# DLRM tower: seven 1000-row tables looked up by float32r one-hot matmuls instead of gathers, with transposes moved between the layers and z, h1, h2 buffers reduced

A Trainium2 kernel in raw Bass, reviewed for correctness before it was run.

## The reference

~~~python
import numpy as np
import jax
import jax.numpy as jnp
def _softmax(x, axis=-1):
    return jax.nn.softmax(x, axis=axis)
def _gelu(x):
    return jax.nn.gelu(x, approximate=True)
def _silu(x):
    return jax.nn.silu(x)
def _sigmoid(x):
    return jax.nn.sigmoid(x)
def _layernorm(x, axis=-1, eps=1e-05):
    m = jnp.mean(x, axis=axis, keepdims=True)
    v = jnp.var(x, axis=axis, keepdims=True)
    return (x - m) / jnp.sqrt(v + eps)
def _scatter_add(tgt, idx, src, axis=0):
    return tgt.at[idx].add(src)
def _segment_sum(src, seg, n):
    return jax.ops.segment_sum(src, seg, n)
kernel_name = 'mk_dlrm_tower_d1_rec_r8_ef52c9'
def setup_inputs(seed: int=0):
    np.random.seed(seed)
    _w = jnp.asarray
    def _rec_inputs():
        import jax
        import jax.numpy as jnp
        _tk = jax.random.key(seed)
        ids = jnp.stack([jax.random.randint(jax.random.fold_in(_tk, 200 + f), (512,), 0, v, jnp.int32) for f, v in enumerate([1250, 12500, 12500, 1250, 125000, 12500, 1250, 1250, 1000, 1000, 1000, 12500, 1000, 12500, 12500, 12500, 1250, 1250, 12500, 1250, 1000, 1000, 1000, 1250, 1250, 1000])], axis=1)
        tbl_0 = 0.05 * jax.random.normal(jax.random.fold_in(_tk, 500 + 0), (1250, 128), jnp.float32)
        tbl_1 = 0.05 * jax.random.normal(jax.random.fold_in(_tk, 500 + 1), (12500, 128), jnp.float32)
        tbl_2 = 0.05 * jax.random.normal(jax.random.fold_in(_tk, 500 + 2), (12500, 128), jnp.float32)
        tbl_3 = 0.05 * jax.random.normal(jax.random.fold_in(_tk, 500 + 3), (1250, 128), jnp.float32)
        tbl_4 = 0.05 * jax.random.normal(jax.random.fold_in(_tk, 500 + 4), (125000, 128), jnp.float32)
        tbl_5 = 0.05 * jax.random.normal(jax.random.fold_in(_tk, 500 + 5), (12500, 128), jnp.float32)
        tbl_6 = 0.05 * jax.random.normal(jax.random.fold_in(_tk, 500 + 6), (1250, 128), jnp.float32)
        tbl_7 = 0.05 * jax.random.normal(jax.random.fold_in(_tk, 500 + 7), (1250, 128), jnp.float32)
        tbl_8 = 0.05 * jax.random.normal(jax.random.fold_in(_tk, 500 + 8), (1000, 128), jnp.float32)
        tbl_9 = 0.05 * jax.random.normal(jax.random.fold_in(_tk, 500 + 9), (1000, 128), jnp.float32)
        tbl_10 = 0.05 * jax.random.normal(jax.random.fold_in(_tk, 500 + 10), (1000, 128), jnp.float32)
        tbl_11 = 0.05 * jax.random.normal(jax.random.fold_in(_tk, 500 + 11), (12500, 128), jnp.float32)
        tbl_12 = 0.05 * jax.random.normal(jax.random.fold_in(_tk, 500 + 12), (1000, 128), jnp.float32)
        tbl_13 = 0.05 * jax.random.normal(jax.random.fold_in(_tk, 500 + 13), (12500, 128), jnp.float32)
        tbl_14 = 0.05 * jax.random.normal(jax.random.fold_in(_tk, 500 + 14), (12500, 128), jnp.float32)
        tbl_15 = 0.05 * jax.random.normal(jax.random.fold_in(_tk, 500 + 15), (12500, 128), jnp.float32)
        tbl_16 = 0.05 * jax.random.normal(jax.random.fold_in(_tk, 500 + 16), (1250, 128), jnp.float32)
        tbl_17 = 0.05 * jax.random.normal(jax.random.fold_in(_tk, 500 + 17), (1250, 128), jnp.float32)
        tbl_18 = 0.05 * jax.random.normal(jax.random.fold_in(_tk, 500 + 18), (12500, 128), jnp.float32)
        tbl_19 = 0.05 * jax.random.normal(jax.random.fold_in(_tk, 500 + 19), (1250, 128), jnp.float32)
        tbl_20 = 0.05 * jax.random.normal(jax.random.fold_in(_tk, 500 + 20), (1000, 128), jnp.float32)
        tbl_21 = 0.05 * jax.random.normal(jax.random.fold_in(_tk, 500 + 21), (1000, 128), jnp.float32)
        tbl_22 = 0.05 * jax.random.normal(jax.random.fold_in(_tk, 500 + 22), (1000, 128), jnp.float32)
        tbl_23 = 0.05 * jax.random.normal(jax.random.fold_in(_tk, 500 + 23), (1250, 128), jnp.float32)
        tbl_24 = 0.05 * jax.random.normal(jax.random.fold_in(_tk, 500 + 24), (1250, 128), jnp.float32)
        tbl_25 = 0.05 * jax.random.normal(jax.random.fold_in(_tk, 500 + 25), (1000, 128), jnp.float32)
        _rk = jax.random.fold_in(_tk, 7)
        r_dense_x = -0.000514642 + 1.00011 * jax.random.normal(jax.random.fold_in(_rk, 101), (512, 128), jnp.float32)
        W_top1 = 0.0456912 * jax.random.normal(jax.random.fold_in(_tk, 801), (479, 512), jnp.float32)
        W_top2 = 0.0441942 * jax.random.normal(jax.random.fold_in(_tk, 802), (512, 256), jnp.float32)
        W_top3 = 0.0625 * jax.random.normal(jax.random.fold_in(_tk, 803), (256, 1), jnp.float32)
        b_top1 = jnp.zeros((512,), jnp.float32)
        b_top2 = jnp.zeros((256,), jnp.float32)
        return (r_dense_x, ids, tbl_0, tbl_1, tbl_2, tbl_3, tbl_4, tbl_5, tbl_6, tbl_7, tbl_8, tbl_9, tbl_10, tbl_11, tbl_12, tbl_13, tbl_14, tbl_15, tbl_16, tbl_17, tbl_18, tbl_19, tbl_20, tbl_21, tbl_22, tbl_23, tbl_24, tbl_25, W_top1, b_top1, W_top2, b_top2, W_top3)
    r_dense_x, ids, tbl_0, tbl_1, tbl_2, tbl_3, tbl_4, tbl_5, tbl_6, tbl_7, tbl_8, tbl_9, tbl_10, tbl_11, tbl_12, tbl_13, tbl_14, tbl_15, tbl_16, tbl_17, tbl_18, tbl_19, tbl_20, tbl_21, tbl_22, tbl_23, tbl_24, tbl_25, W_top1, b_top1, W_top2, b_top2, W_top3 = _rec_inputs()
    def _L0_rec_setup():
        import jax, jax.numpy as jnp
        import numpy as np
        F = 26
        D = 128
        B = 2048
        _TRIU_I, _TRIU_J = np.triu_indices(F + 1, k=1)
        _TRIU_I = jnp.asarray(_TRIU_I)
        _TRIU_J = jnp.asarray(_TRIU_J)
        key = jax.random.key(seed)
        k1, k2 = jax.random.split(key)
        sparse_x = jax.random.normal(k1, (B, F, D), dtype=jnp.float32)
        dense_x = jax.random.normal(k2, (B, D), dtype=jnp.float32)
        return {'sparse_x': sparse_x, 'dense_x': dense_x}
    _L0_rec_all = _L0_rec_setup()
    _L0_rec_in = {k: v for k, v in _L0_rec_all.items() if k in ()}
    del _L0_rec_all
    return {'r_dense_x': r_dense_x, 'ids': ids, 'tbl_0': tbl_0, 'tbl_1': tbl_1, 'tbl_2': tbl_2, 'tbl_3': tbl_3, 'tbl_4': tbl_4, 'tbl_5': tbl_5, 'tbl_6': tbl_6, 'tbl_7': tbl_7, 'tbl_8': tbl_8, 'tbl_9': tbl_9, 'tbl_10': tbl_10, 'tbl_11': tbl_11, 'tbl_12': tbl_12, 'tbl_13': tbl_13, 'tbl_14': tbl_14, 'tbl_15': tbl_15, 'tbl_16': tbl_16, 'tbl_17': tbl_17, 'tbl_18': tbl_18, 'tbl_19': tbl_19, 'tbl_20': tbl_20, 'tbl_21': tbl_21, 'tbl_22': tbl_22, 'tbl_23': tbl_23, 'tbl_24': tbl_24, 'tbl_25': tbl_25, 'W_top1': W_top1, 'b_top1': b_top1, 'W_top2': W_top2, 'b_top2': b_top2, 'W_top3': W_top3}
def reference(r_dense_x, ids, tbl_0, tbl_1, tbl_2, tbl_3, tbl_4, tbl_5, tbl_6, tbl_7, tbl_8, tbl_9, tbl_10, tbl_11, tbl_12, tbl_13, tbl_14, tbl_15, tbl_16, tbl_17, tbl_18, tbl_19, tbl_20, tbl_21, tbl_22, tbl_23, tbl_24, tbl_25, W_top1, b_top1, W_top2, b_top2, W_top3):
    import jax
    import jax.numpy as jnp
    def _L0_rec_ref(sparse_x, dense_x):
        import jax, jax.numpy as jnp
        import numpy as np
        F = 26
        D = 128
        B = 2048
        _TRIU_I, _TRIU_J = np.triu_indices(F + 1, k=1)
        _TRIU_I = jnp.asarray(_TRIU_I)
        _TRIU_J = jnp.asarray(_TRIU_J)
        combined = jnp.concatenate([sparse_x, dense_x[:, None, :]], axis=1)
        interact = jnp.einsum('bfd,bgd->bfg', combined, combined)
        return interact[:, _TRIU_I, _TRIU_J]
    e = jnp.stack([tbl_0[ids[:, 0]], tbl_1[ids[:, 1]], tbl_2[ids[:, 2]], tbl_3[ids[:, 3]], tbl_4[ids[:, 4]], tbl_5[ids[:, 5]], tbl_6[ids[:, 6]], tbl_7[ids[:, 7]], tbl_8[ids[:, 8]], tbl_9[ids[:, 9]], tbl_10[ids[:, 10]], tbl_11[ids[:, 11]], tbl_12[ids[:, 12]], tbl_13[ids[:, 13]], tbl_14[ids[:, 14]], tbl_15[ids[:, 15]], tbl_16[ids[:, 16]], tbl_17[ids[:, 17]], tbl_18[ids[:, 18]], tbl_19[ids[:, 19]], tbl_20[ids[:, 20]], tbl_21[ids[:, 21]], tbl_22[ids[:, 22]], tbl_23[ids[:, 23]], tbl_24[ids[:, 24]], tbl_25[ids[:, 25]]], axis=1)
    z = _L0_rec_ref(e, r_dense_x)
    z = z.reshape(z.shape[0], -1)
    h = jnp.concatenate([z, r_dense_x], axis=1)
    h = jnp.maximum(h @ W_top1 + b_top1, 0.0)
    h = jnp.maximum(h @ W_top2 + b_top2, 0.0)
    y = h @ W_top3
    return y
_drawn_inputs = setup_inputs
def setup_inputs(seed=0):
    import zlib
    import numpy as np
    out = dict(_drawn_inputs(seed))
    spreads = {'b_top1': (0.0, 0.1), 'b_top2': (0.0, 0.1)}
    factors = {}
    for name, (base, spread) in spreads.items():
        noise = np.random.default_rng([zlib.crc32(name.encode()), seed]).standard_normal(out[name].shape)
        drawn = base * np.exp(spread * noise) if base else spread * noise
        out[name] = jnp.asarray(drawn.astype(out[name].dtype))
    for name, factor in factors.items():
        out[name] = (out[name] * factor).astype(out[name].dtype)
    return out
~~~

## The kernel before

This version passed the check below.

~~~python
from contextlib import ExitStack
import concourse.bass as bass
from concourse import mybir
F32 = mybir.dt.float32
I32 = mybir.dt.int32
ALU = mybir.AluOpType
ACT = mybir.ActivationFunctionType
P = 128
D = 128
BATCH = 512
TABLES = 26
VECTORS = TABLES + 1
DENSE = TABLES
TILES = BATCH // P
QUADS = 4
ROWS = P // QUADS
PER = 7
COLS = QUADS * PER
GROUP = QUADS
GROUPS = P // GROUP
BANK = 512
GPB = BANK // (GROUP * COLS)
UNIT_BANKS = 2
GPU = GPB * UNIT_BANKS
UNITS = GROUPS // GPU
CHUNK = BANK // P
CHUNKS = -(-VECTORS // CHUNK)
H1, H2 = 512, 256
N1, N2 = H1 // P, H2 // P
def pair_row(i, j):
    i, j = min(i, j), max(i, j)
    return i * VECTORS - i * (i + 1) // 2 + j - i - 1
def build(nc, r_dense_x, ids, tables, w1_pairs, w1_dense, w2, w3, b1, b2, out):
    with ExitStack() as ctx:
        def sb(name, shape, dt=F32):
            return ctx.enter_context(nc.sbuf_tensor(name, shape, dt))
        def psum(name, shape):
            return ctx.enter_context(nc.psum_tensor(name, shape, F32))
        def sem(name):
            return ctx.enter_context(nc.semaphore(name))
        ids_sb = sb("ids_sb", [P, TILES, TABLES], I32)
        rows = sb("rows", [P, TILES, VECTORS, D])
        xt = sb("xt", [P, BATCH, ROWS])
        z = sb("z", [P, TILES, PER, P])
        w1p_sb = sb("w1p_sb", [P, PER, H1])
        w1d_sb = sb("w1d_sb", [P, H1])
        w2_sb = sb("w2_sb", [P, N1, H2])
        w3_sb = sb("w3_sb", [P, N2])
        b1_sb = sb("b1_sb", [P, N1])
        b2_sb = sb("b2_sb", [P, N2])
        h1 = sb("h1", [P, 2, N1, P])
        h2 = sb("h2", [P, 2, N2, P])
        y = sb("y", [1, BATCH])
        ident = sb("ident", [P, P])
        ps_t = psum("ps_t", [P, 2, BANK])
        ps_g = psum("ps_g", [P, 2, UNIT_BANKS, BANK])
        ps_m = psum("ps_m", [P, 2, BANK])
        ids_landed = sem("ids_landed")
        dense_landed = sem("dense_landed")
        w1_landed = sem("w1_landed")
        w23_landed = sem("w23_landed")
        biases_landed = sem("biases_landed")
        rows_landed = [[sem(f"rows_landed_{t}_{c}") for c in range(CHUNKS)] for t in range(TILES)]
        ident_zeroed = sem("ident_zeroed")
        ident_ready = sem("ident_ready")
        pads_zeroed = sem("pads_zeroed")
        transposed = sem("transposed")
        xt_dve = sem("xt_dve")
        xt_act = sem("xt_act")
        gram_done = sem("gram_done")
        z_dve = sem("z_dve")
        z_act = sem("z_act")
        l1_done = sem("l1_done")
        h1_dve = sem("h1_dve")
        h1_act = sem("h1_act")
        l2_done = sem("l2_done")
        h2_act = sem("h2_act")
        l3_done = sem("l3_done")
        y_dve = sem("y_dve")
        y_stored = sem("y_stored")
        def chunk_slots(c):
            return range(c * CHUNK, min((c + 1) * CHUNK, VECTORS))
        def chunks_before(t, parity):
            return len([k for k in range(t * CHUNKS) if k % 2 == parity])
        def move_chunk(copy, k):
            t, c = divmod(k, CHUNKS)
            s = chunk_slots(c)
            src = ps_t[:, k % 2, 0:len(s) * P].rearrange("d (s b) -> d b s", b=P)
            return copy(xt[:, t * P:(t + 1) * P, s.start:s.stop], src)
        def move_gram(copy, n, quads):
            t, u = divmod(n, UNITS)
            for q in quads:
                for r in range(QUADS):
                    src = ps_g[ROWS * q:ROWS * (q + 1), n % 2, :, 0:GPB * GROUP * COLS].rearrange(
                        "p k (g m) -> p k g m", g=GPB)[:, :, :, q * COLS + r * PER:q * COLS + (r + 1) * PER]
                    lo = q * GROUPS + u * GPU
                    dst = z[ROWS * r:ROWS * (r + 1), t, :, lo:lo + GPU].rearrange("p c (k g) -> p k g c", k=UNIT_BANKS)
                    last = copy(dst, src)
            return last
        block = ctx.enter_context(nc.Block())
        @block.sync
        def _(sp):
            sp.dma_start(ids_sb[:], ids.rearrange("(t p) f -> p t f", p=P)).then_inc(ids_landed, 16)
            sp.dma_start(rows[:, :, DENSE, :], r_dense_x.rearrange("(t p) d -> p t d", p=P)).then_inc(dense_landed, 16)
            sp.dma_start(w1d_sb[:], w1_dense).then_inc(w1_landed, 16)
            sp.dma_start(w1p_sb[:], w1_pairs).then_inc(w1_landed, 16)
            sp.dma_start(w2_sb[:], w2.rearrange("(k p) n -> p k n", p=P)).then_inc(w23_landed, 16)
            sp.dma_start(w3_sb[:], w3).then_inc(w23_landed, 16)
            sp.dma_start(b1_sb[:], b1).then_inc(biases_landed, 16)
            sp.dma_start(b2_sb[:], b2).then_inc(biases_landed, 16)
            sp.wait_ge(y_dve, TILES)
            sp.dma_start(out, y[:]).then_inc(y_stored, 16)
            sp.wait_ge(y_stored, 16)
        @block.gpsimd
        def _(pool):
            pool.memset(ident[:], 0.0).then_inc(ident_zeroed, 1)
            pool.wait_ge(ident_zeroed, 1)
            pool.affine_select(out=ident[:], in_=ident[:], compare_op=ALU.not_equal, fill=1.0, base=0,
                               pattern=[[-1, P]], channel_multiplier=1).then_inc(ident_ready, 1)
            pool.wait_ge(ids_landed, 16)
            for t in range(TILES):
                for c in range(CHUNKS):
                    for f in chunk_slots(c):
                        if f != DENSE:
                            pool.indirect_dma_start(
                                out=rows[:, t, f, :], out_offset=None, in_=tables[f],
                                in_offset=bass.IndirectOffsetOnAxis(ap=ids_sb[:, t, f:f + 1], axis=0),
                            ).then_inc(rows_landed[t][c], 16)
        @block.tensor
        def _(pe):
            pe.wait_ge(ident_ready, 1)
            for t in range(TILES):
                for c in range(CHUNKS):
                    k = t * CHUNKS + c
                    s = chunk_slots(c)
                    pe.wait_ge(rows_landed[t][c], 16 * len([f for f in s if f != DENSE]))
                    if DENSE in s:
                        pe.wait_ge(dense_landed, 16)
                    if k >= 2:
                        pe.wait_ge(xt_act if k % 2 else xt_dve, k // 2)
                    for i, f in enumerate(s):
                        last = pe.transpose(ps_t[:, k % 2, i * P:(i + 1) * P], rows[:, t, f, :], ident[:])
                    last.then_inc(transposed, 1)
                pe.wait_ge(pads_zeroed, 1)
                pe.wait_ge(xt_dve, chunks_before(t + 1, 0))
                pe.wait_ge(xt_act, chunks_before(t + 1, 1))
                for u in range(UNITS):
                    n = t * UNITS + u
                    if n >= 2:
                        pe.wait_ge(z_dve, n - 1)
                        pe.wait_ge(z_act, n - 1)
                    for g in range(GPU):
                        b = t * P + (u * GPU + g) * GROUP
                        at = (g % GPB) * GROUP * COLS
                        last = pe.matmul(ps_g[:, n % 2, g // GPB, at:at + GROUP * COLS],
                                         xt[:, b:b + GROUP, :], xt[:, b:b + GROUP, 0:COLS], start=True, stop=True)
                    last.then_inc(gram_done, 1)
                if t == 0:
                    pe.wait_ge(w1_landed, 32)
                if t >= 1:
                    pe.wait_ge(h2_act, t)
                    pe.wait_ge(y_dve, t)
                pe.wait_ge(z_dve, (t + 1) * UNITS)
                pe.wait_ge(z_act, (t + 1) * UNITS)
                dense = xt[:, t * P:(t + 1) * P, DENSE].rearrange("d (g q) -> d q g", q=GROUP)
                for n in range(N1):
                    dst = ps_m[:, n // 2, (n % 2) * P:(n % 2 + 1) * P]
                    pe.matmul(dst, w1d_sb[:, n * P:(n + 1) * P], dense, start=True, stop=False)
                    for c in range(PER):
                        last = pe.matmul(dst, w1p_sb[:, c, n * P:(n + 1) * P], z[:, t, c, :],
                                         start=False, stop=(c == PER - 1))
                    if n % 2:
                        last.then_inc(l1_done, 1)
                if t == 0:
                    pe.wait_ge(w23_landed, 32)
                pe.wait_ge(h1_dve, t + 1)
                pe.wait_ge(h1_act, t + 1)
                for m in range(N2):
                    for n in range(N1):
                        last = pe.matmul(ps_m[:, 0, m * P:(m + 1) * P], w2_sb[:, n, m * P:(m + 1) * P],
                                         h1[:, t % 2, n, :], start=(n == 0), stop=(n == N1 - 1))
                last.then_inc(l2_done, 1)
                pe.wait_ge(h2_act, t + 1)
                for m in range(N2):
                    last = pe.matmul(ps_m[0:1, 1, 0:P], w3_sb[:, m:m + 1], h2[:, t % 2, m, :],
                                     start=(m == 0), stop=(m == N2 - 1))
                last.then_inc(l3_done, 1)
        @block.vector
        def _(dve):
            dve.memset(xt[:, :, VECTORS:ROWS], 0.0).then_inc(pads_zeroed, 1)
            for t in range(TILES):
                for k in range(t * CHUNKS, (t + 1) * CHUNKS):
                    if k % 2 == 0:
                        dve.wait_ge(transposed, k + 1)
                        move_chunk(dve.tensor_copy, k).then_inc(xt_dve, 1)
                for n in range(t * UNITS, (t + 1) * UNITS):
                    dve.wait_ge(gram_done, n + 1)
                    move_gram(dve.tensor_copy, n, (0, 1)).then_inc(z_dve, 1)
                if t == 0:
                    dve.wait_ge(biases_landed, 32)
                dve.wait_ge(l1_done, 2 * t + 1)
                for n in range(N1 // 2):
                    last = dve.tensor_scalar(h1[:, t % 2, n, :], ps_m[:, 0, n * P:(n + 1) * P],
                                             b1_sb[:, n:n + 1], 0.0, ALU.add, ALU.max)
                last.then_inc(h1_dve, 1)
                dve.wait_ge(l3_done, t + 1)
                dve.tensor_copy(y[0:1, t * P:(t + 1) * P].rearrange("p (g q) -> p q g", q=GROUP),
                                ps_m[0:1, 1, 0:P].rearrange("p (q g) -> p q g", q=GROUP)).then_inc(y_dve, 1)
        @block.scalar
        def _(act):
            for t in range(TILES):
                for k in range(t * CHUNKS, (t + 1) * CHUNKS):
                    if k % 2 == 1:
                        act.wait_ge(transposed, k + 1)
                        move_chunk(act.copy, k).then_inc(xt_act, 1)
                for n in range(t * UNITS, (t + 1) * UNITS):
                    act.wait_ge(gram_done, n + 1)
                    move_gram(act.copy, n, (2, 3)).then_inc(z_act, 1)
                if t == 0:
                    act.wait_ge(biases_landed, 32)
                act.wait_ge(l1_done, 2 * t + 2)
                for n in range(N1 // 2, N1):
                    last = act.activation(h1[:, t % 2, n, :], ps_m[:, 1, (n % 2) * P:(n % 2 + 1) * P],
                                          ACT.Relu, bias=b1_sb[:, n:n + 1])
                last.then_inc(h1_act, 1)
                act.wait_ge(l2_done, t + 1)
                for m in range(N2):
                    last = act.activation(h2[:, t % 2, m, :], ps_m[:, 0, m * P:(m + 1) * P],
                                          ACT.Relu, bias=b2_sb[:, m:m + 1])
                last.then_inc(h2_act, 1)
def kernel(**inputs):
    import numpy as np
    import concourse.bacc as bacc
    from concourse.bass_utils import run_bass_kernel_spmd
    w1 = np.asarray(inputs["W_top1"])
    pairs = VECTORS * (VECTORS - 1) // 2
    w1_pairs = np.zeros((P, PER, H1), w1.dtype)
    for column in range(VECTORS):
        for i in range(column + 1, VECTORS):
            w1_pairs[ROWS * (column // PER) + i, column % PER] = w1[pair_row(column, i)]
    arrays = {
        "r_dense_x": np.asarray(inputs["r_dense_x"]),
        "ids": np.asarray(inputs["ids"]),
        **{f"tbl_{f}": np.asarray(inputs[f"tbl_{f}"]) for f in range(TABLES)},
        "w1_pairs": w1_pairs,
        "w1_dense": w1[pairs:],
        "w2": np.asarray(inputs["W_top2"]),
        "w3": np.asarray(inputs["W_top3"]).reshape(N2, P).T,
        "b1": np.asarray(inputs["b_top1"]).reshape(N1, P).T,
        "b2": np.asarray(inputs["b_top2"]).reshape(N2, P).T,
    }
    arrays = {f"{name}_dram": np.ascontiguousarray(a) for name, a in arrays.items()}
    nc = bacc.Bacc("TRN2", target_bir_lowering=False, num_devices=1)
    aps = {name: nc.dram_tensor(name, a.shape, mybir.dt.from_np(a.dtype), kind="ExternalInput").ap()
           for name, a in arrays.items()}
    out = nc.dram_tensor("out_dram", (1, BATCH), F32, kind="ExternalOutput").ap()
    build(nc, aps["r_dense_x_dram"], aps["ids_dram"], [aps[f"tbl_{f}_dram"] for f in range(TABLES)],
          aps["w1_pairs_dram"], aps["w1_dense_dram"], aps["w2_dram"], aps["w3_dram"],
          aps["b1_dram"], aps["b2_dram"], out)
    result = run_bass_kernel_spmd(nc, [arrays], core_ids=[0])
    return result.results[0]["out_dram"].reshape(BATCH, 1)
~~~

## The change

Seven of the eight 1000-row tables leave the indirect-DMA gather and are read whole into SBUF. TensorE spreads each table's ids over 125 partitions. VectorE and ScalarE turn them into one-hot rows, and sixteen float32r matmuls over a hi/lo split of the table write the looked-up vectors straight into the transposed layout. Slots are reordered as gathered, dense, hot, and the rows of W_top1 are permuted to match. Transposes of the next batch tile are slotted between the gram and MLP steps so that TensorE stays fed while the remaining gathers land.

~~~diff
--- before.py
+++ after.py
@@ -1,17 +1,26 @@
 from contextlib import ExitStack
 import concourse.bass as bass
 from concourse import mybir
 F32 = mybir.dt.float32
+F32R = mybir.dt.float32r
 I32 = mybir.dt.int32
 ALU = mybir.AluOpType
 ACT = mybir.ActivationFunctionType
 P = 128
 D = 128
 BATCH = 512
 TABLES = 26
 VECTORS = TABLES + 1
-DENSE = TABLES
+HOT_ROWS = 1000
+HOT = 7
+HOT_CHUNKS = 8
+HOT_P = HOT_ROWS // HOT_CHUNKS
+HOT_DVE = 5
+HOT_ACT = HOT_CHUNKS - HOT_DVE
+HOT_ORDER = (0, 1, 5, 2, 3, 6, 4, 7)
+GATHERED = TABLES - HOT
+DENSE = GATHERED
 TILES = BATCH // P
 QUADS = 4
 ROWS = P // QUADS
 PER = 7
@@ -23,40 +32,65 @@
 UNIT_BANKS = 2
 GPU = GPB * UNIT_BANKS
 UNITS = GROUPS // GPU
 CHUNK = BANK // P
-CHUNKS = -(-VECTORS // CHUNK)
+CHUNKS = -(-(GATHERED + 1) // CHUNK)
 H1, H2 = 512, 256
 N1, N2 = H1 // P, H2 // P
 def pair_row(i, j):
     i, j = min(i, j), max(i, j)
     return i * VECTORS - i * (i + 1) // 2 + j - i - 1
-def build(nc, r_dense_x, ids, tables, w1_pairs, w1_dense, w2, w3, b1, b2, out):
+def slot_tables(row_counts):
+    hot = [f for f, rows in enumerate(row_counts) if rows == HOT_ROWS][:HOT]
+    return [f for f in range(TABLES) if f not in hot], hot
+def build(nc, r_dense_x, ids, hot_ids, codes, gathered_tables, hot_tables, w1_pairs, w1_dense, w2, w3, b1, b2, out):
     with ExitStack() as ctx:
         def sb(name, shape, dt=F32):
             return ctx.enter_context(nc.sbuf_tensor(name, shape, dt))
         def psum(name, shape):
             return ctx.enter_context(nc.psum_tensor(name, shape, F32))
         def sem(name):
             return ctx.enter_context(nc.semaphore(name))
-        ids_sb = sb("ids_sb", [P, TILES, TABLES], I32)
-        rows = sb("rows", [P, TILES, VECTORS, D])
+        ids_sb = sb("ids_sb", [P, TILES, GATHERED], I32)
+        hot_ids_sb = sb("hot_ids_sb", [HOT, BATCH], I32)
+        hot_ids_r = sb("hot_ids_r", [HOT, BATCH], F32R)
+        select = sb("select", [HOT, HOT, HOT_P], F32R)
+        codes_sb = sb("codes_sb", [HOT_P, 2, HOT_CHUNKS])
+        table = sb("table", [HOT_P, 2, HOT_CHUNKS * D])
+        hi = sb("hi", [HOT_P, 2, HOT_CHUNKS * D], F32R)
+        lo = sb("lo", [HOT_P, 2, HOT_CHUNKS * D], F32R)
+        onehot = sb("onehot", [HOT_P, 2, HOT_CHUNKS, BATCH], F32R)
+        distance = sb("distance", [HOT_P, HOT_ACT, BATCH])
+        rows = sb("rows", [P, TILES, GATHERED + 1, D])
         xt = sb("xt", [P, BATCH, ROWS])
-        z = sb("z", [P, TILES, PER, P])
+        z = sb("z", [P, 2, PER, P])
         w1p_sb = sb("w1p_sb", [P, PER, H1])
         w1d_sb = sb("w1d_sb", [P, H1])
         w2_sb = sb("w2_sb", [P, N1, H2])
         w3_sb = sb("w3_sb", [P, N2])
         b1_sb = sb("b1_sb", [P, N1])
         b2_sb = sb("b2_sb", [P, N2])
-        h1 = sb("h1", [P, 2, N1, P])
-        h2 = sb("h2", [P, 2, N2, P])
+        h1 = sb("h1", [P, N1, P])
+        h2 = sb("h2", [P, N2, P])
         y = sb("y", [1, BATCH])
         ident = sb("ident", [P, P])
         ps_t = psum("ps_t", [P, 2, BANK])
         ps_g = psum("ps_g", [P, 2, UNIT_BANKS, BANK])
         ps_m = psum("ps_m", [P, 2, BANK])
         ids_landed = sem("ids_landed")
+        hot_ids_landed = sem("hot_ids_landed")
+        codes_landed = sem("codes_landed")
+        table_landed = [sem(f"table_landed_{i}") for i in range(2)]
+        hot_ids_ready = sem("hot_ids_ready")
+        select_ready = sem("select_ready")
+        hi_ready = sem("hi_ready")
+        lo_ready = sem("lo_ready")
+        ids_spread = sem("ids_spread")
+        hot_dve = sem("hot_dve")
+        hot_act = sem("hot_act")
+        distances = sem("distances")
+        looked_up = sem("looked_up")
+        xt_hot = sem("xt_hot")
         dense_landed = sem("dense_landed")
         w1_landed = sem("w1_landed")
         w23_landed = sem("w23_landed")
         biases_landed = sem("biases_landed")
@@ -78,9 +112,9 @@
         l3_done = sem("l3_done")
         y_dve = sem("y_dve")
         y_stored = sem("y_stored")
         def chunk_slots(c):
-            return range(c * CHUNK, min((c + 1) * CHUNK, VECTORS))
+            return range(c * CHUNK, min((c + 1) * CHUNK, GATHERED + 1))
         def chunks_before(t, parity):
             return len([k for k in range(t * CHUNKS) if k % 2 == parity])
         def move_chunk(copy, k):
             t, c = divmod(k, CHUNKS)
@@ -93,16 +127,31 @@
                 for r in range(QUADS):
                     src = ps_g[ROWS * q:ROWS * (q + 1), n % 2, :, 0:GPB * GROUP * COLS].rearrange(
                         "p k (g m) -> p k g m", g=GPB)[:, :, :, q * COLS + r * PER:q * COLS + (r + 1) * PER]
                     lo = q * GROUPS + u * GPU
-                    dst = z[ROWS * r:ROWS * (r + 1), t, :, lo:lo + GPU].rearrange("p c (k g) -> p k g c", k=UNIT_BANKS)
+                    dst = z[ROWS * r:ROWS * (r + 1), t % 2, :, lo:lo + GPU].rearrange("p c (k g) -> p k g c", k=UNIT_BANKS)
                     last = copy(dst, src)
             return last
+        def transposes_after(t, step):
+            chunks = [k for k in range((t + 1) * CHUNKS, min((t + 2) * CHUNKS, TILES * CHUNKS)) if k >= HOT]
+            cut = {"gram": (None, -2), "layer 1": (-2, -1), "layer 2": (-1, None)}[step]
+            return chunks[slice(*cut)]
         block = ctx.enter_context(nc.Block())
         @block.sync
         def _(sp):
-            sp.dma_start(ids_sb[:], ids.rearrange("(t p) f -> p t f", p=P)).then_inc(ids_landed, 16)
+            def load_table(i):
+                src = hot_tables[i].rearrange("(p c) d -> p (c d)", c=HOT_CHUNKS)
+                if i >= 2:
+                    sp.wait_ge(lo_ready, i - 1)
+                whole = HOT_P // 16 * 16
+                sp.dma_start(table[0:whole, i % 2, :], src[0:whole]).then_inc(table_landed[i % 2], 16)
+                sp.dma_start(table[whole:HOT_P, i % 2, :], src[whole:HOT_P]).then_inc(table_landed[i % 2], 16)
+            sp.dma_start(hot_ids_sb[:], hot_ids).then_inc(hot_ids_landed, 16)
+            load_table(0)
+            load_table(1)
             sp.dma_start(rows[:, :, DENSE, :], r_dense_x.rearrange("(t p) d -> p t d", p=P)).then_inc(dense_landed, 16)
+            for i in range(2, HOT):
+                load_table(i)
             sp.dma_start(w1d_sb[:], w1_dense).then_inc(w1_landed, 16)
             sp.dma_start(w1p_sb[:], w1_pairs).then_inc(w1_landed, 16)
             sp.dma_start(w2_sb[:], w2.rearrange("(k p) n -> p k n", p=P)).then_inc(w23_landed, 16)
             sp.dma_start(w3_sb[:], w3).then_inc(w23_landed, 16)
@@ -122,27 +171,56 @@
                 for c in range(CHUNKS):
                     for f in chunk_slots(c):
                         if f != DENSE:
                             pool.indirect_dma_start(
-                                out=rows[:, t, f, :], out_offset=None, in_=tables[f],
+                                out=rows[:, t, f, :], out_offset=None, in_=gathered_tables[f],
                                 in_offset=bass.IndirectOffsetOnAxis(ap=ids_sb[:, t, f:f + 1], axis=0),
                             ).then_inc(rows_landed[t][c], 16)
         @block.tensor
         def _(pe):
+            def spread_ids(i):
+                for e in range(2):
+                    last = pe.matmul(ps_g[0:HOT_P, e, i % 2, :], select[:, i, :], hot_ids_r[:], start=True, stop=True)
+                last.then_inc(ids_spread, 1)
+            def look_up(i):
+                pe.wait_ge(hi_ready, i + 1)
+                pe.wait_ge(lo_ready, i + 1)
+                if i >= 2:
+                    pe.wait_ge(xt_hot, i - 1)
+                for c in HOT_ORDER:
+                    if c < HOT_DVE:
+                        pe.wait_ge(hot_dve, i * HOT_DVE + c + 1)
+                    else:
+                        pe.wait_ge(hot_act, i * HOT_ACT + c - HOT_DVE + 1)
+                    for half in (hi, lo):
+                        last = pe.matmul(ps_m[:, i % 2, :], half[:, i % 2, c * D:(c + 1) * D], onehot[:, i % 2, c, :],
+                                         start=(c == HOT_ORDER[0] and half is hi),
+                                         stop=(c == HOT_ORDER[-1] and half is lo))
+                last.then_inc(looked_up, 1)
+            def transpose_chunk(k):
+                t, c = divmod(k, CHUNKS)
+                s = chunk_slots(c)
+                pe.wait_ge(rows_landed[t][c], 16 * len([f for f in s if f != DENSE]))
+                if DENSE in s:
+                    pe.wait_ge(dense_landed, 16)
+                if k >= 2:
+                    pe.wait_ge(xt_act if k % 2 else xt_dve, k // 2)
+                for i, f in enumerate(s):
+                    last = pe.transpose(ps_t[:, k % 2, i * P:(i + 1) * P], rows[:, t, f, :], ident[:])
+                last.then_inc(transposed, 1)
+            pe.wait_ge(hot_ids_ready, 1)
+            pe.wait_ge(select_ready, 1)
+            spread_ids(0)
+            spread_ids(1)
             pe.wait_ge(ident_ready, 1)
+            for i in range(HOT):
+                look_up(i)
+                if i + 2 < HOT:
+                    spread_ids(i + 2)
+                transpose_chunk(i)
             for t in range(TILES):
-                for c in range(CHUNKS):
-                    k = t * CHUNKS + c
-                    s = chunk_slots(c)
-                    pe.wait_ge(rows_landed[t][c], 16 * len([f for f in s if f != DENSE]))
-                    if DENSE in s:
-                        pe.wait_ge(dense_landed, 16)
-                    if k >= 2:
-                        pe.wait_ge(xt_act if k % 2 else xt_dve, k // 2)
-                    for i, f in enumerate(s):
-                        last = pe.transpose(ps_t[:, k % 2, i * P:(i + 1) * P], rows[:, t, f, :], ident[:])
-                    last.then_inc(transposed, 1)
-                pe.wait_ge(pads_zeroed, 1)
+                pe.wait_ge(pads_zeroed, 1 + t // 2)
+                pe.wait_ge(xt_hot, HOT)
                 pe.wait_ge(xt_dve, chunks_before(t + 1, 0))
                 pe.wait_ge(xt_act, chunks_before(t + 1, 1))
                 for u in range(UNITS):
                     n = t * UNITS + u
@@ -154,8 +232,10 @@
                         at = (g % GPB) * GROUP * COLS
                         last = pe.matmul(ps_g[:, n % 2, g // GPB, at:at + GROUP * COLS],
                                          xt[:, b:b + GROUP, :], xt[:, b:b + GROUP, 0:COLS], start=True, stop=True)
                     last.then_inc(gram_done, 1)
+                for k in transposes_after(t, "gram"):
+                    transpose_chunk(k)
                 if t == 0:
                     pe.wait_ge(w1_landed, 32)
                 if t >= 1:
                     pe.wait_ge(h2_act, t)
@@ -166,82 +246,159 @@
                 for n in range(N1):
                     dst = ps_m[:, n // 2, (n % 2) * P:(n % 2 + 1) * P]
                     pe.matmul(dst, w1d_sb[:, n * P:(n + 1) * P], dense, start=True, stop=False)
                     for c in range(PER):
-                        last = pe.matmul(dst, w1p_sb[:, c, n * P:(n + 1) * P], z[:, t, c, :],
+                        last = pe.matmul(dst, w1p_sb[:, c, n * P:(n + 1) * P], z[:, t % 2, c, :],
                                          start=False, stop=(c == PER - 1))
                     if n % 2:
                         last.then_inc(l1_done, 1)
+                for k in transposes_after(t, "layer 1"):
+                    transpose_chunk(k)
                 if t == 0:
                     pe.wait_ge(w23_landed, 32)
                 pe.wait_ge(h1_dve, t + 1)
                 pe.wait_ge(h1_act, t + 1)
                 for m in range(N2):
                     for n in range(N1):
                         last = pe.matmul(ps_m[:, 0, m * P:(m + 1) * P], w2_sb[:, n, m * P:(m + 1) * P],
-                                         h1[:, t % 2, n, :], start=(n == 0), stop=(n == N1 - 1))
+                                         h1[:, n, :], start=(n == 0), stop=(n == N1 - 1))
                 last.then_inc(l2_done, 1)
+                for k in transposes_after(t, "layer 2"):
+                    transpose_chunk(k)
                 pe.wait_ge(h2_act, t + 1)
                 for m in range(N2):
-                    last = pe.matmul(ps_m[0:1, 1, 0:P], w3_sb[:, m:m + 1], h2[:, t % 2, m, :],
+                    last = pe.matmul(ps_m[0:1, 1, 0:P], w3_sb[:, m:m + 1], h2[:, m, :],
                                      start=(m == 0), stop=(m == N2 - 1))
                 last.then_inc(l3_done, 1)
         @block.vector
         def _(dve):
-            dve.memset(xt[:, :, VECTORS:ROWS], 0.0).then_inc(pads_zeroed, 1)
-            for t in range(TILES):
-                for k in range(t * CHUNKS, (t + 1) * CHUNKS):
+            def move_chunks(chunks):
+                for k in chunks:
                     if k % 2 == 0:
                         dve.wait_ge(transposed, k + 1)
                         move_chunk(dve.tensor_copy, k).then_inc(xt_dve, 1)
+            def cut_lo(i):
+                dve.wait_ge(hi_ready, i + 1)
+                if i >= 2:
+                    dve.wait_ge(looked_up, i - 1)
+                dve.tensor_tensor(lo[:, i % 2, :], table[:, i % 2, :], hi[:, i % 2, :].bitcast(F32),
+                                  ALU.subtract).then_inc(lo_ready, 1)
+            half = BATCH // 2
+            dve.memset(xt[:, 0:half, VECTORS:ROWS], 0.0).then_inc(pads_zeroed, 1)
+            dve.wait_ge(ident_ready, 1)
+            dve.tensor_copy(select[:], ident[0:HOT, 0:HOT, None].broadcast_to([HOT, HOT, HOT_P])).then_inc(select_ready, 1)
+            dve.wait_ge(hot_ids_landed, 16)
+            dve.tensor_copy(hot_ids_r[:], hot_ids_sb[:]).then_inc(hot_ids_ready, 1)
+            dve.wait_ge(codes_landed, 16)
+            for i in range(HOT):
+                dve.wait_ge(ids_spread, i + 1)
+                if i >= 2:
+                    dve.wait_ge(looked_up, i - 1)
+                for c in range(HOT_DVE):
+                    if i == 0 and c == 2:
+                        cut_lo(0)
+                    dve.tensor_scalar(onehot[:, i % 2, c, :], ps_g[0:HOT_P, 0, i % 2, :], codes_sb[:, 0, c:c + 1],
+                                      None, ALU.is_equal).then_inc(hot_dve, 1)
+                if i + 1 < HOT:
+                    cut_lo(i + 1)
+                move_chunks(range(i - 1, i) if i else ())
+            dve.memset(xt[:, half:BATCH, VECTORS:ROWS], 0.0).then_inc(pads_zeroed, 1)
+            move_chunks(range(HOT - 1, HOT))
+            for t in range(TILES):
                 for n in range(t * UNITS, (t + 1) * UNITS):
                     dve.wait_ge(gram_done, n + 1)
                     move_gram(dve.tensor_copy, n, (0, 1)).then_inc(z_dve, 1)
+                move_chunks(transposes_after(t, "gram"))
                 if t == 0:
                     dve.wait_ge(biases_landed, 32)
                 dve.wait_ge(l1_done, 2 * t + 1)
                 for n in range(N1 // 2):
-                    last = dve.tensor_scalar(h1[:, t % 2, n, :], ps_m[:, 0, n * P:(n + 1) * P],
+                    last = dve.tensor_scalar(h1[:, n, :], ps_m[:, 0, n * P:(n + 1) * P],
                                              b1_sb[:, n:n + 1], 0.0, ALU.add, ALU.max)
                 last.then_inc(h1_dve, 1)
+                move_chunks(transposes_after(t, "layer 1"))
+                move_chunks(transposes_after(t, "layer 2"))
                 dve.wait_ge(l3_done, t + 1)
                 dve.tensor_copy(y[0:1, t * P:(t + 1) * P].rearrange("p (g q) -> p q g", q=GROUP),
                                 ps_m[0:1, 1, 0:P].rearrange("p (q g) -> p q g", q=GROUP)).then_inc(y_dve, 1)
         @block.scalar
         def _(act):
-            for t in range(TILES):
-                for k in range(t * CHUNKS, (t + 1) * CHUNKS):
+            def move_chunks(chunks):
+                for k in chunks:
                     if k % 2 == 1:
                         act.wait_ge(transposed, k + 1)
                         move_chunk(act.copy, k).then_inc(xt_act, 1)
+            def cut_hi(i):
+                act.wait_ge(table_landed[i % 2], 32 * (i // 2 + 1))
+                if i >= 2:
+                    act.wait_ge(looked_up, i - 1)
+                act.copy(hi[:, i % 2, :], table[:, i % 2, :]).then_inc(hi_ready, 1)
+            def move_hot(i):
+                act.wait_ge(looked_up, i + 1)
+                act.copy(xt[:, :, DENSE + 1 + i], ps_m[:, i % 2, :]).then_inc(xt_hot, 1)
+            act.dma_start(ids_sb[:], ids).then_inc(ids_landed, 16)
+            act.dma_start(codes_sb[:], codes).then_inc(codes_landed, 16)
+            cut_hi(0)
+            act.wait_ge(codes_landed, 16)
+            for i in range(HOT):
+                act.wait_ge(ids_spread, i + 1)
+                if i >= 2:
+                    act.wait_ge(looked_up, i - 1)
+                for c in range(HOT_ACT):
+                    act.activation(distance[:, c, :], ps_g[0:HOT_P, 1, i % 2, :], ACT.Abs,
+                                   bias=codes_sb[:, 1, HOT_DVE + c:HOT_DVE + c + 1]).then_inc(distances, 1)
+                    if c >= 1:
+                        act.wait_ge(distances, i * HOT_ACT + c)
+                        act.activation(onehot[:, i % 2, HOT_DVE + c - 1, :], distance[:, c - 1, :], ACT.Relu,
+                                       scale=-1.0, bias=1.0).then_inc(hot_act, 1)
+                act.wait_ge(distances, (i + 1) * HOT_ACT)
+                act.activation(onehot[:, i % 2, HOT_CHUNKS - 1, :], distance[:, HOT_ACT - 1, :], ACT.Relu,
+                               scale=-1.0, bias=1.0).then_inc(hot_act, 1)
+                if i >= 1:
+                    move_hot(i - 1)
+                if i + 1 < HOT:
+                    cut_hi(i + 1)
+                move_chunks(range(i - 1, i) if i else ())
+            move_hot(HOT - 1)
+            move_chunks(range(HOT - 1, HOT))
+            for t in range(TILES):
                 for n in range(t * UNITS, (t + 1) * UNITS):
                     act.wait_ge(gram_done, n + 1)
                     move_gram(act.copy, n, (2, 3)).then_inc(z_act, 1)
+                move_chunks(transposes_after(t, "gram"))
                 if t == 0:
                     act.wait_ge(biases_landed, 32)
                 act.wait_ge(l1_done, 2 * t + 2)
                 for n in range(N1 // 2, N1):
-                    last = act.activation(h1[:, t % 2, n, :], ps_m[:, 1, (n % 2) * P:(n % 2 + 1) * P],
+                    last = act.activation(h1[:, n, :], ps_m[:, 1, (n % 2) * P:(n % 2 + 1) * P],
                                           ACT.Relu, bias=b1_sb[:, n:n + 1])
                 last.then_inc(h1_act, 1)
+                move_chunks(transposes_after(t, "layer 1"))
                 act.wait_ge(l2_done, t + 1)
                 for m in range(N2):
-                    last = act.activation(h2[:, t % 2, m, :], ps_m[:, 0, m * P:(m + 1) * P],
+                    last = act.activation(h2[:, m, :], ps_m[:, 0, m * P:(m + 1) * P],
                                           ACT.Relu, bias=b2_sb[:, m:m + 1])
                 last.then_inc(h2_act, 1)
+                move_chunks(transposes_after(t, "layer 2"))
 def kernel(**inputs):
     import numpy as np
     import concourse.bacc as bacc
     from concourse.bass_utils import run_bass_kernel_spmd
+    gathered, hot = slot_tables([inputs[f"tbl_{f}"].shape[0] for f in range(TABLES)])
+    vector_of_slot = gathered + [TABLES] + hot
+    ids = np.asarray(inputs["ids"])
     w1 = np.asarray(inputs["W_top1"])
     pairs = VECTORS * (VECTORS - 1) // 2
     w1_pairs = np.zeros((P, PER, H1), w1.dtype)
     for column in range(VECTORS):
         for i in range(column + 1, VECTORS):
-            w1_pairs[ROWS * (column // PER) + i, column % PER] = w1[pair_row(column, i)]
+            w1_pairs[ROWS * (column // PER) + i, column % PER] = w1[pair_row(vector_of_slot[column], vector_of_slot[i])]
+    row_numbers = np.arange(HOT_ROWS, dtype=np.float32).reshape(HOT_P, HOT_CHUNKS)
     arrays = {
         "r_dense_x": np.asarray(inputs["r_dense_x"]),
-        "ids": np.asarray(inputs["ids"]),
+        "ids": ids[:, gathered].reshape(TILES, P, GATHERED).transpose(1, 0, 2),
+        "hot_ids": ids[:, hot].T,
+        "codes": np.stack([row_numbers, -row_numbers], axis=1),
         **{f"tbl_{f}": np.asarray(inputs[f"tbl_{f}"]) for f in range(TABLES)},
         "w1_pairs": w1_pairs,
         "w1_dense": w1[pairs:],
         "w2": np.asarray(inputs["W_top2"]),
@@ -253,9 +410,10 @@
     nc = bacc.Bacc("TRN2", target_bir_lowering=False, num_devices=1)
     aps = {name: nc.dram_tensor(name, a.shape, mybir.dt.from_np(a.dtype), kind="ExternalInput").ap()
            for name, a in arrays.items()}
     out = nc.dram_tensor("out_dram", (1, BATCH), F32, kind="ExternalOutput").ap()
-    build(nc, aps["r_dense_x_dram"], aps["ids_dram"], [aps[f"tbl_{f}_dram"] for f in range(TABLES)],
+    build(nc, aps["r_dense_x_dram"], aps["ids_dram"], aps["hot_ids_dram"], aps["codes_dram"],
+          [aps[f"tbl_{f}_dram"] for f in gathered], [aps[f"tbl_{f}_dram"] for f in hot],
           aps["w1_pairs_dram"], aps["w1_dense_dram"], aps["w2_dram"], aps["w3_dram"],
           aps["b1_dram"], aps["b2_dram"], out)
     result = run_bass_kernel_spmd(nc, [arrays], core_ids=[0])
     return result.results[0]["out_dram"].reshape(BATCH, 1)
~~~

## The check

The check is the build for the chip, then a run in the instruction-level simulator with its race detector on. The run must end, and the outputs must be finite and agree with the reference within bounds. The ways it can end:

A. it passes
B. a data race: two accesses to the same memory (SBUF, PSUM or DRAM) that nothing orders, a PSUM bank conflict among them
C. a semaphore race: a wait that different increments can meet, or an increment or clear that is not ordered with a wait and can change what the wait sees
D. deadlock or hang: instructions wait on each other for ever, whether the build finds the cycle, the simulator stops, or the run times out
E. NaN or inf turns up in an output or on the way
F. wrong values: finite, but they differ from the reference by more than the check allows
G. a read of memory that was never written or still holds another tile's data, or an access out of bounds
H. the build refuses the kernel: no space, an operand or instruction that the hardware rules do not allow, or a check of the builder such as low-precision accumulation
I. the chip stops the program with an error

## The review, before the run

**Space.** The SBUF tensors sum to about 211,260 bytes per partition; `xt` 65,536, `rows` 40,960 and `onehot` 32,768 are the largest. The SBUF page of the Trainium skill gives 224 KiB less 16 KiB of descriptor scratch, which is about 208 KiB. It fits with about 1.4 KiB spare after padding. PSUM stays at 2+4+2 = 8 banks.

**table / hi / lo.** Each table lands by two DMAs of 16, and `act.wait_ge(table_landed[i % 2], 32 * (i // 2 + 1))` needs both. Load i waits `lo_ready, i - 1`. `cut_lo(i-2)` itself waited on `hi_ready`, so both readers of the slot are done. No later load can add to a semaphore that is still being waited on. `cut_hi(i)` and `cut_lo(i)` wait `looked_up, i - 1`, which is `look_up(i-2)`, the last reader of the slot.

**onehot.** Writers on both engines wait `looked_up, i - 1`. TensorE waits `i * HOT_DVE + c + 1` or `i * HOT_ACT + c - HOT_DVE + 1`. Increments are 5 and 3 per table, so the counts match.

**ps_g as id spread.** `spread_ids(i + 2)` follows `look_up(i)`, which has waited for all eight one-hots of table i. VectorE reads bank e=0 and ScalarE bank e=1, so they share no bank. The first gram units follow `look_up(6)`, so every id read is over.

**ps_m.** `look_up(i)` waits `xt_hot, i - 1`. Only the first of its sixteen matmuls has `start`, and nothing else writes that bank meanwhile. Layer 1 comes after `pe.wait_ge(xt_hot, HOT)`.

**Transposes.** CHUNKS is 5. Chunks 0–6 go in the lookup loop, then 7/8/9, 10–12/13/14 and 15–17/18/19. All engines walk the same lists. `k // 2` is the right count for chunk k-2 in either parity; for example k=12 needs xt_dve 6, which covers chunks 0 to 10. No cycle appears: chunk k-2 is always moved earlier than the point where its mover needs chunk k.

**Smaller buffers.** `z[:, t % 2]` is rewritten two tiles later, after `l1_done`, `h1_act` and `l3_done` have ordered the old reads. `h1` is rewritten by VectorE after `l3_done` of the previous tile and by ScalarE after `l2_done`. `h2` is rewritten after `l2_done` of this tile, which follows `y_dve` of the previous one.

**Pads.** Half 0 covers tiles 0 and 1, and `1 + t // 2` asks for the second memset from tile 2. Columns 0–19, 20–26 and 27–31 of `xt` are all written before the gram.

**Layout.** Partition p, chunk c holds row 8p+c in both `codes` and the table view. `vector_of_slot` puts dense at slot 19 and hot i at 20+i, as `DENSE + 1 + i` does. `pair_row` sorts its arguments.

**Numerics.** Ids below 1000 need ten bits. `Relu(1 - |id - row|)` is exactly 0 or 1. The hi/lo split restores nearly all fp32 bits.

**Doubtful places.**
- `distance` has one copy. Read after write is guarded by `act.wait_ge(distances, ...)`. The next table's Abs overwrites what the previous Relu read with only ScalarE program order between them, because `look_up(i)`, which waits for those Relus, comes after `spread_ids(i+1)`. The TensorE page of the Trainium skill calls ScalarE strict FIFO, and several instructions lie between, so this write after read should be accepted.
- `spread_ids` is a float32r matmul with 125 stationary columns, an odd count, into 125 partitions. A builder rule on float32r shapes could refuse it. Every float32r operand is written by an instruction with a float32r output, and `hi` is read back through `.bitcast(F32)`, so the dtype side looks deliberate and consistent.

The `distance` reuse deserves the least trust, then the float32r shape.

Chances: A 0.67, B 0.11, C 0.02, D 0.03, E 0.01, F 0.04, G 0.02, H 0.09, I 0.01.

Forecast: A

## The result

The version failed with a data race.

~~~text
RaceCondition: Single-core race (core 0)
WRITE(distance) without proper synchronization with prior op READ(distance) which is Activation instruction #8, but this WRITE is only synchronized with Activation instructions through #7.
Prior Instruction I-1288 : ACT Activation wait:S[distances]>=2 out=[dt.float32r@onehot_set+3072:[[8192, 125], [1, 512]]] in=[dt.float32@distance_set+512:[[1536, 125], [1, 512]], 1, -1, 0] func=ActivationFunctionType.Relu  update:S[hot_act]++1
Current Instruction I-1295 : ACT Activation out=[dt.float32@distance_set+512:[[1536, 125], [1, 512]]] in=[dt.float32@ps_g_set+1536:[[2048, 125], [1, 512]], dt.float32@codes_sb_set+14:[[16, 125], [1, 1]], 1, 0] func=ActivationFunctionType.Abs  update:S[distances]++1
~~~

## The repair

A later version passed the same check. Against the failing version:

~~~diff
--- before.py
+++ after.py
@@ -343,6 +343,8 @@
                 act.wait_ge(ids_spread, i + 1)
                 if i >= 2:
                     act.wait_ge(looked_up, i - 1)
+                if i >= 1:
+                    act.wait_ge(hot_act, i * HOT_ACT)
                 for c in range(HOT_ACT):
                     act.activation(distance[:, c, :], ps_g[0:HOT_P, 1, i % 2, :], ACT.Abs,
                                    bias=codes_sb[:, 1, HOT_DVE + c:HOT_DVE + c + 1]).then_inc(distances, 1)
~~~

## Why

`distance` has a single copy of three slices, and ScalarE is both its only writer and its only reader. In each table's trip, Abs writes `distance[:, c, :]` and Relu reads it one step later. The next table's Abs then writes the same slice.

**Placing the two instructions.**
- The prior instruction writes `onehot_set+3072`. That is 6 × 512, so chunk 6 of half 0, and it reads `distance_set+512`, slice 1. Its wait `S[distances]>=2` equals `i * HOT_ACT + c` with i = 0 and c = 2. It is the Relu of slice 1 in trip 0.
- The current instruction writes `distance_set+512`, reads bias `codes_sb_set+14` (8 + 5 + 1, so c = 1) and reads `ps_g_set+1536` (1024 + 512, so odd i). It is the Abs of slice 1 in an odd trip. The count below makes that trip 1.

**Counting ScalarE's instructions.** The two `act.dma_start` calls are 1 and 2, and the copy of `cut_hi(0)` is 3. Trip 0 then gives:
- Abs 0 is 4, Abs 1 is 5, Relu 0 is 6.
- Abs 2 is 7, Relu 1 is 8, Relu 2 is 9.

The message does not say what it numbers, but this count gives 8 for the prior Relu, as printed.

**What trip 1 knows.** The last wait by which ScalarE learns of its own progress is `act.wait_ge(distances, (i + 1) * HOT_ACT)`, which is 3 in trip 0. It is met by Abs 2, instruction 7. That gives "through #7", and Relu 1 is the next instruction.

Nothing later in trip 0 or at the head of trip 1 adds knowledge of Relu 1. `cut_hi(1)` waits only on `table_landed`. `ids_spread >= 2` comes from `spread_ids(1)`, which TensorE issues before `look_up(0)`, so before any wait on `hot_act`. At the head of a trip `looked_up` is waited on only from i = 2, and, like the wait in `move_hot(i - 2)` one trip earlier, it covers `look_up(i-2)`, never the Relus of trip i-1.

**Only slice 1 is bare.**
- Abs 0 overwrites what Relu 0, instruction 6, read. That lies within "through #7".
- Abs 2 of trip 1 comes after the wait `distances >= 4` of step c = 1. Abs 0 of trip 1 meets that wait, and it follows Relu 2 of trip 0.
- Abs 1 is issued before that wait, with knowledge that ends one instruction short.

By the same arithmetic slice 1 is unordered in every trip from i = 1. The tool reports the first.

**The repair.** It consists of two lines, `if i >= 1:` and `act.wait_ge(hot_act, i * HOT_ACT)`, placed before the Abs loop. Each trip's three Relus increment `hot_act`, and ScalarE alone does so. The value 3i therefore means that every Relu through trip i-1 has completed, which orders all three slices.

The wait cannot block for ever: all 3i Relus precede it on the same engine and wait only on still earlier Abs instructions. It adds a true completion edge, so it cures the ordering the checker asked for. A wait of 3i - 1, placed before Abs 1, would cover slice 1 alone (not run).

The repair contains nothing else, and the repaired version passes. The rest of the change therefore satisfies the check as it stands.

## On a chip

Harm is unlikely, though nothing shown measures this write after read on ScalarE. The Trainium skill's page "ScalarE: Activation LUTs" gives an overlap of about 93 ns between back-to-back ACTIVATEs, and the code puts Relu 2, the 1024-column copy of `cut_hi` and Abs 0 between the reader and the writer. That points to an order the checker does not credit rather than to corrupted values, but this is inference.

## The review in hindsight

The review named the cause and still chose A. It wrote that the next Abs overwrites what the previous Relu read "with only ScalarE program order between them". It also gave the right reason: `look_up(i)` comes after `spread_ids(i+1)`. The step that went wrong is "so this write after read should be accepted". That took a strict FIFO queue as proof of completion in the checker's eyes, and no line or tool message shown supported it.

The code hinted otherwise. The same loop puts `act.wait_ge(distances, ...)` between an Abs and a Relu on one engine, so for the read after write on `distance` the kernel itself does not rely on ScalarE program order.

The review also stopped at "the previous Relu" without taking the slices apart. Counting waits per slice shows that slices 0 and 2 are covered by the waits on `distances`, and that slice 1 misses by exactly one instruction. An uncovered reuse, pinned down by that count, should have raised B well above 0.11.

## What to carry to other kernels

When one engine both writes and reads a scratch buffer without a second copy, check the reuse across loop trips as well as the read after write inside a trip. For each slice, look among the semaphore waits before the overwrite for one that, directly or through another engine, implies that the old reader has completed. If there is none, and no explicit drain of that engine stands between the two, expect the race detector to report a race, even on a single in-order engine. Here a wait on the reader's own completion semaphore, at the count of the previous trip, closed it.
